# Reordering of the GpSimd stream in the layer-1 gated FP4 feed-forward loop, with the hidden product split into halves

A Trainium2 kernel in raw Bass, reviewed for correctness before it was run.

## The reference

~~~python
import numpy as np
import jax
import jax.numpy as jnp
def _softmax(x, axis=-1):
    return jax.nn.softmax(x, axis=axis)
def _gelu(x):
    return jax.nn.gelu(x, approximate=True)
def _silu(x):
    return jax.nn.silu(x)
def _sigmoid(x):
    return jax.nn.sigmoid(x)
def _layernorm(x, axis=-1, eps=1e-05):
    m = jnp.mean(x, axis=axis, keepdims=True)
    v = jnp.var(x, axis=axis, keepdims=True)
    return (x - m) / jnp.sqrt(v + eps)
def _scatter_add(tgt, idx, src, axis=0):
    return tgt.at[idx].add(src)
def _segment_sum(src, seg, n):
    return jax.ops.segment_sum(src, seg, n)
kernel_name = 'mk_recurrent_d2_jaxref_r8_05c400'
def setup_inputs(seed: int=0):
    np.random.seed(seed)
    _w = jnp.asarray
    def _L0_attn_setup():
        import jax, jax.numpy as jnp
        import numpy as np
        D_MODEL, D_QKV, N_HEADS = (128, 64, 16)
        key = jax.random.key(seed)
        k_x, k_qkv, k_out = jax.random.split(key, 3)
        X = jax.random.normal(k_x, (2, 256, D_MODEL), dtype=jnp.float32)
        W_qkv = jax.random.normal(k_qkv, (D_MODEL, 3 * D_QKV * N_HEADS), dtype=jnp.float32) * D_MODEL ** (-0.5)
        W_out = jax.random.normal(k_out, (D_QKV * N_HEADS, D_MODEL), dtype=jnp.float32) * (D_QKV * N_HEADS) ** (-0.5)
        return {'X': X, 'W_qkv': W_qkv, 'W_out': W_out}
    _L0_attn_in = _L0_attn_setup()
    def _L0_ffn_setup():
        import jax, jax.numpy as jnp
        import numpy as np
        TOP_K = 2
        def _mlp(x, w_fc, w_proj):
            return jnp.square(jax.nn.relu(x @ w_fc.T)) @ w_proj.T
        key = jax.random.key(seed)
        ks = jax.random.split(key, 6)
        B, S, D, E = (4, 256, 128, 8)
        d_ff = 4 * D
        x = jax.random.normal(ks[0], (B, S, D), dtype=jnp.float32)
        router_w = jax.random.normal(ks[1], (E, D), dtype=jnp.float32) * 0.02
        w_fc = jax.random.normal(ks[2], (E, d_ff, D), dtype=jnp.float32) * 0.02
        w_proj = jax.random.normal(ks[3], (E, D, d_ff), dtype=jnp.float32) * 0.02
        shared_fc = jax.random.normal(ks[4], (d_ff, D), dtype=jnp.float32) * 0.02
        shared_proj = jax.random.normal(ks[5], (D, d_ff), dtype=jnp.float32) * 0.02
        return {'x': x, 'router_w': router_w, 'w_fc': w_fc, 'w_proj': w_proj, 'shared_fc': shared_fc, 'shared_proj': shared_proj}
    _L0_ffn_in = _L0_ffn_setup()
    def _L1_attn_setup():
        import jax, jax.numpy as jnp
        import numpy as np
        EPS = 1e-06
        def _rmsnorm(x, w):
            x32 = x.astype(jnp.float32)
            n = x32 * jax.lax.rsqrt(jnp.mean(x32 * x32, axis=-1, keepdims=True) + EPS)
            return n.astype(x.dtype) * w
        def _reference_tuple_inner(u, dt, A, Bmat, C, D, norm_w):
            u = _rmsnorm(u, norm_w)
            Bsz, T, _ = u.shape
            dts = jax.nn.sigmoid(dt)
            a = jnp.exp(-dts * jnp.abs(A))
            t = jnp.arange(T, dtype=jnp.float32)
            h = dts[:, None] * a[:, None] ** t[None, :]
            u_proj = jnp.einsum('bti,is->bst', u, Bmat)
            k = jnp.flip(h, axis=1)[:, None, :]
            x = jax.lax.conv_general_dilated(u_proj, k, window_strides=(1,), padding=[(T - 1, T - 1)], dimension_numbers=('NCW', 'OIW', 'NCW'), feature_group_count=u_proj.shape[1])[:, :, :T]
            x = jnp.transpose(x, (0, 2, 1))
            y = jnp.einsum('bts,so->bto', x, C) + D
            return (y, x[:, -1])
        key = jax.random.key(seed)
        ks = jax.random.split(key, 8)
        I, S, O = (128, 64, 128)
        Bsz, T = (4, 256)
        return {'u': jax.random.normal(ks[0], (Bsz, T, I), dtype=jnp.float32), 'dt': jax.random.normal(ks[1], (S,), dtype=jnp.float32), 'A': jax.random.normal(ks[2], (S,), dtype=jnp.float32), 'Bmat': jax.random.normal(ks[3], (I, S), dtype=jnp.float32) / np.sqrt(S), 'C': jax.random.normal(ks[4], (S, O), dtype=jnp.float32) / np.sqrt(S), 'D': jax.random.normal(ks[5], (O,), dtype=jnp.float32), 'norm_w': jnp.ones((I,), dtype=jnp.float32)}
    _L1_attn_in = _L1_attn_setup()
    def _L1_ffn_setup():
        import jax, jax.numpy as jnp
        import numpy as np
        BLOCK = 16
        _GRID = jnp.array([0.0, 0.5, 1.0, 1.5, 2.0, 3.0, 4.0, 6.0], dtype=jnp.float32)
        _MID = jnp.array([0.25, 0.75, 1.25, 1.75, 2.5, 3.5, 5.0], dtype=jnp.float32)
        def fp4_quant_dequant(x):
            shape = x.shape
            xb = x.reshape(shape[:-1] + (shape[-1] // BLOCK, BLOCK))
            scale = jnp.max(jnp.abs(xb), axis=-1, keepdims=True) / 6.0
            scale = jnp.maximum(scale, jnp.float32(1e-12))
            xn = xb / scale
            idx = jnp.searchsorted(_MID, jnp.abs(xn))
            q = _GRID[idx] * jnp.sign(xn) * scale
            return q.reshape(shape)
        def fp4_linear(x, w):
            xq = fp4_quant_dequant(x)
            wq = fp4_quant_dequant(w)
            return jnp.einsum('bsk,nk->bsn', xq, wq)
        key = jax.random.key(seed)
        k1, k2, k3, k4 = jax.random.split(key, 4)
        H, I = (128, 352)
        x = jax.random.normal(k1, (4, 512, H), dtype=jnp.float32)
        w_gate = jax.random.normal(k2, (I, H), dtype=jnp.float32) * 0.02
        w_up = jax.random.normal(k3, (I, H), dtype=jnp.float32) * 0.02
        w_down = jax.random.normal(k4, (H, I), dtype=jnp.float32) * 0.02
        return {'x': x, 'w_gate': w_gate, 'w_up': w_up, 'w_down': w_down}
    _L1_ffn_in = _L1_ffn_setup()
    _d = {'L0_attn_X': _L0_attn_in['X'], 'L0_attn_W_qkv': _L0_attn_in['W_qkv'], 'L0_attn_W_out': _L0_attn_in['W_out'], 'L0_ffn_router_w': _L0_ffn_in['router_w'], 'L0_ffn_w_fc': _L0_ffn_in['w_fc'], 'L0_ffn_w_proj': _L0_ffn_in['w_proj'], 'L0_ffn_shared_fc': _L0_ffn_in['shared_fc'], 'L0_ffn_shared_proj': _L0_ffn_in['shared_proj'], 'L1_attn_dt': _L1_attn_in['dt'], 'L1_attn_A': _L1_attn_in['A'], 'L1_attn_Bmat': _L1_attn_in['Bmat'], 'L1_attn_C': _L1_attn_in['C'], 'L1_attn_D': _L1_attn_in['D'], 'L1_attn_norm_w': _L1_attn_in['norm_w'], 'L1_ffn_w_gate': _L1_ffn_in['w_gate'], 'L1_ffn_w_up': _L1_ffn_in['w_up'], 'L1_ffn_w_down': _L1_ffn_in['w_down']}
    _x0 = _d['L0_attn_X']
    _d['L0_attn_X'] = jax.random.normal(jax.random.fold_in(jax.random.key(seed), 1), (4, 1024, 128), dtype=_x0.dtype)
    del _x0
    return _d
def reference(L0_attn_X, L0_attn_W_qkv, L0_attn_W_out, L0_ffn_router_w, L0_ffn_w_fc, L0_ffn_w_proj, L0_ffn_shared_fc, L0_ffn_shared_proj, L1_attn_dt, L1_attn_A, L1_attn_Bmat, L1_attn_C, L1_attn_D, L1_attn_norm_w, L1_ffn_w_gate, L1_ffn_w_up, L1_ffn_w_down):
    def _L0_attn_ref(X, W_qkv, W_out):
        import jax, jax.numpy as jnp
        import numpy as np
        D_MODEL, D_QKV, N_HEADS = (128, 64, 16)
        b, s, _ = X.shape
        h, d = (N_HEADS, D_QKV)
        scale = d ** 0.5
        qkv = X @ W_qkv
        qkv = qkv.reshape(b, s, h, d, 3)
        q, k, v = (qkv[..., 0], qkv[..., 1], qkv[..., 2])
        scores = jnp.einsum('bqhd,bkhd->bhqk', q, k) / scale
        weights = jax.nn.softmax(scores, axis=-1)
        attn = jnp.einsum('bhqk,bkhd->bqhd', weights, v)
        return attn.reshape(b, s, h * d) @ W_out
    def _L0_ffn_ref(x, router_w, w_fc, w_proj, shared_fc, shared_proj):
        import jax, jax.numpy as jnp
        import numpy as np
        TOP_K = 2
        def _mlp(x, w_fc, w_proj):
            return jnp.square(jax.nn.relu(x @ w_fc.T)) @ w_proj.T
        B, S, D = x.shape
        E = router_w.shape[0]
        T = B * S
        flat = x.reshape(T, D)
        logits = flat @ router_w.T
        probs = jax.nn.softmax(logits.astype(jnp.float32), axis=-1)
        topk_p, topk_i = jax.lax.top_k(probs, TOP_K)
        topk_w = (topk_p / jnp.maximum(topk_p.sum(-1, keepdims=True), 1e-09)).astype(flat.dtype)
        combine = jnp.zeros((T, E), dtype=flat.dtype)
        combine = combine.at[jnp.arange(T)[:, None], topk_i].add(topk_w)
        out = jnp.zeros_like(flat)
        for e in range(E):
            out = out + _mlp(flat, w_fc[e], w_proj[e]) * combine[:, e:e + 1]
        out = out + _mlp(flat, shared_fc, shared_proj)
        return out.reshape(B, S, D)
    def _L1_attn_ref(u, dt, A, Bmat, C, D, norm_w):
        import jax, jax.numpy as jnp
        import numpy as np
        EPS = 1e-06
        def _rmsnorm(x, w):
            x32 = x.astype(jnp.float32)
            n = x32 * jax.lax.rsqrt(jnp.mean(x32 * x32, axis=-1, keepdims=True) + EPS)
            return n.astype(x.dtype) * w
        def _reference_tuple_inner(u, dt, A, Bmat, C, D, norm_w):
            u = _rmsnorm(u, norm_w)
            Bsz, T, _ = u.shape
            dts = jax.nn.sigmoid(dt)
            a = jnp.exp(-dts * jnp.abs(A))
            t = jnp.arange(T, dtype=jnp.float32)
            h = dts[:, None] * a[:, None] ** t[None, :]
            u_proj = jnp.einsum('bti,is->bst', u, Bmat)
            k = jnp.flip(h, axis=1)[:, None, :]
            x = jax.lax.conv_general_dilated(u_proj, k, window_strides=(1,), padding=[(T - 1, T - 1)], dimension_numbers=('NCW', 'OIW', 'NCW'), feature_group_count=u_proj.shape[1])[:, :, :T]
            x = jnp.transpose(x, (0, 2, 1))
            y = jnp.einsum('bts,so->bto', x, C) + D
            return (y, x[:, -1])
        return _reference_tuple_inner(u, dt, A, Bmat, C, D, norm_w)[0]
    def _L1_ffn_ref(x, w_gate, w_up, w_down):
        import jax, jax.numpy as jnp
        import numpy as np
        BLOCK = 16
        _GRID = jnp.array([0.0, 0.5, 1.0, 1.5, 2.0, 3.0, 4.0, 6.0], dtype=jnp.float32)
        _MID = jnp.array([0.25, 0.75, 1.25, 1.75, 2.5, 3.5, 5.0], dtype=jnp.float32)
        def fp4_quant_dequant(x):
            shape = x.shape
            xb = x.reshape(shape[:-1] + (shape[-1] // BLOCK, BLOCK))
            scale = jnp.max(jnp.abs(xb), axis=-1, keepdims=True) / 6.0
            scale = jnp.maximum(scale, jnp.float32(1e-12))
            xn = xb / scale
            idx = jnp.searchsorted(_MID, jnp.abs(xn))
            q = _GRID[idx] * jnp.sign(xn) * scale
            return q.reshape(shape)
        def fp4_linear(x, w):
            xq = fp4_quant_dequant(x)
            wq = fp4_quant_dequant(w)
            return jnp.einsum('bsk,nk->bsn', xq, wq)
        gate = fp4_linear(x, w_gate)
        y = fp4_linear(x, w_up)
        h = jax.nn.silu(gate) * y
        return fp4_linear(h, w_down)
    x = L0_attn_X
    xn = _layernorm(x, axis=-1)
    s = _L0_attn_ref(xn, L0_attn_W_qkv, L0_attn_W_out)
    g = _silu(_L0_ffn_ref(xn, L0_ffn_router_w, L0_ffn_w_fc, L0_ffn_w_proj, L0_ffn_shared_fc, L0_ffn_shared_proj))
    x = x + s * g
    xn = _layernorm(x, axis=-1)
    s = _L1_attn_ref(xn, L1_attn_dt, L1_attn_A, L1_attn_Bmat, L1_attn_C, L1_attn_D, L1_attn_norm_w)
    g = _silu(_L1_ffn_ref(xn, L1_ffn_w_gate, L1_ffn_w_up, L1_ffn_w_down))
    x = x + s * g
    return x
_drawn_inputs = setup_inputs
def setup_inputs(seed=0):
    import zlib
    import numpy as np
    out = dict(_drawn_inputs(seed))
    spreads = {'L1_attn_norm_w': (1.0, 0.6)}
    factors = {'L0_attn_W_qkv': 8.0,
     'L0_attn_W_out': 8.0,
     'L0_ffn_router_w': 8.0,
     'L0_ffn_w_fc': 8.0,
     'L0_ffn_w_proj': 8.0,
     'L0_ffn_shared_fc': 8.0,
     'L0_ffn_shared_proj': 8.0,
     'L1_attn_dt': 8.0,
     'L1_attn_A': 8.0,
     'L1_attn_Bmat': 7.215,
     'L1_attn_C': 7.166,
     'L1_attn_D': 25.246,
     'L1_ffn_w_gate': 5.873,
     'L1_ffn_w_up': 5.74,
     'L1_ffn_w_down': 5.748}
    for name, (base, spread) in spreads.items():
        noise = np.random.default_rng([zlib.crc32(name.encode()), seed]).standard_normal(out[name].shape)
        drawn = base * np.exp(spread * noise) if base else spread * noise
        out[name] = jnp.asarray(drawn.astype(out[name].dtype))
    for name, factor in factors.items():
        out[name] = (out[name] * factor).astype(out[name].dtype)
    return out
~~~

## The kernel before

This version passed the check below.

Parts that the change does not touch are left out, as marked.

~~~python
import concourse.bass as bass
from concourse import mybir
from contextlib import ExitStack
F32 = mybir.dt.float32
F32R = mybir.dt.float32r
U32 = mybir.dt.uint32
ALU = mybir.AluOpType
ACT = mybir.ActivationFunctionType
AX = mybir.AxisListType
B, T, D = 4, 1024, 128
NT = B * T
P = 128
TILES = NT // P
TPB = T // P
CH = 512
NCH = NT // CH
H, DH = 16, 64
PAIRS = H // 2
E, FF = 8, 512
NE = E + 1
FT = FF // P
S = 64
INNER = 352
IB = [(0, 128), (128, 128), (256, 96)]
BLK = 16
LN_EPS = 1e-5
RMS_EPS = 1e-6
# ... lines 28 to 196 left out
def layer0_experts(nc, ctx, g):
    sb, pb, sem = g.scope(ctx)
    KT = NE * FT
    LAG = 3
    NR, NH, NZ = 3, 4, 4
    NW = 2
# ... lines 203 to 236 left out
    with nc.Block() as block:
# ... lines 238 to 246 left out
        def _(pe):
            pe.wait_ge(sel_done, 1)
            with pe.Fori(0, NCH) as c:
# ... lines 250 to 276 left out
                for k in range(KT + LAG):
                    if k < KT:
                        if k and k % FT == 0:
                            pe.wait_ge(cbs_done, c * NE + k // FT)
                        up(k)
# ... lines 282 to 325 left out
        def _(v):
# ... lines 327 to 334 left out
            with v.Fori(0, NCH) as c:
# ... lines 336 to 350 left out
                for k in range(KT + 1):
# ... lines 352 to 355 left out
                    e = (k - FT - LAG) // FT
                    if k >= FT + LAG and (k - FT - LAG) % FT == 1:
                        mix(e)
                mix(NE - 1)
def layer0_attention(nc, ctx, g):
    sb, pb, sem = g.scope(ctx)
    N = B * PAIRS
    KT = T // P
    STEPS = 2 * KT
    CK = 2 * STEPS
    SCALE = DH ** -0.5
    NM = 8
    K2R = DH + NM
    NPR = 8
    HALVES = 16
    HALF_AT = [3, 3, 3, 1, 3, 3, 0, 0]
    ADDS = 2 * (KT - 1)
# ... lines 373 to 383 left out
    V = [sb(f"V{p}", [P, KT, 2 * DH], F32) for p in range(2)]
# ... lines 385 to 414 left out
    LIST = [("K0", 0, "v"), ("K1", 1, "v"), ("den1", 2, "v"), ("Q0", 3, "v"), ("out1", 4, "v"), ("Q1", 5, "v"),
            ("max1", 6, "v"), ("V0", 7, "a"), ("V1", 8, "a"), ("VT0", 9, "a"), ("den0", 10, "v"), ("VT1", 11, "a"),
            ("out0", 12, "v"), ("max0", 14, "v")]
    FIRST = ["K0", "K1", "Q0", "Q1", "V0", "V1", "VT0", "VT1", "max0"]
    LAST = ["den1", "out1"]
    PLACE = {name: i for i, (name, _, _) in enumerate(LIST)}
    STEP = {step: name for name, step, _ in LIST}
    READER = {name: r for name, _, r in LIST}
    PER = {c: sum(r == c for r in READER.values()) for c in "av"}
    AHEAD = {c: sum(READER[n] == c for n in FIRST) for c in "av"}
    READ = {"a": xa_done, "v": xv_done}
# ... lines 426 to 446 left out
    def half_rows(t):
        at = t % KT
        first = sum(HALF_AT[:at])
        return range(first, first + HALF_AT[at])
    def pairs(eng):
        with eng.Fori(0, N // 2) as i:
            for par in range(2):
                yield i * 2 + par, par
    with nc.Block() as block:
# ... lines 456 to 461 left out
        def _(pe):
# ... lines 463 to 533 left out
            for n, par in pairs(pe):
                b = (n + 1) // PAIRS % B
                for t in range(STEPS):
# ... lines 537 to 551 left out
                    if t in STEP:
                        other(n, par, STEP[t], b)
                    for half in halves[2:]:
                        half_row(*half)
                    if t >= 3 and t % 2:
                        values(n, par, t - 3)
                        values(n, par, t - 2)
# ... lines 559 to 563 left out
        def _(act):
# ... lines 565 to 569 left out
            def read(n, name, par):
                if READER[name] == "v" and name[0] not in "KQ":
                    return
                o = bank(n, name)
# ... lines 574 to 588 left out
                elif name in ("VT0", "VT1"):
                    half = int(name[2])
                    tiles = V[par][:, 4 * half:4 * half + 4, :].rearrange("p t d -> p (t d)")
                    nc.scalar.activation(tiles, o[:, :], ACT.Copy).then_inc(xa_done, 1)
            act.wait_ge(w_in, 48)
# ... lines 594 to 712 left out
QS = 8
MAGIC = 1.5 * 2.0 ** 22
# ... lines 715 to 726 left out
            elif k == 2:
                ins = nc.vector.reciprocal(rs, s)
            elif k == 3:
                ins = nc.vector.scalar_tensor_tensor(val, x, 1.0 - 2.0 ** -23, rs.unsqueeze(2).to_broadcast(wide), ALU.mult, ALU.mult)
            elif k == 4:
                ins = nc.vector.tensor_scalar(m.bitcast(U32), val.bitcast(U32), 0x7F800000, None, ALU.bitwise_and)
            elif k == 5:
                ins = nc.vector.tensor_scalar(m, m, 1.0, MAGIC, ALU.max, ALU.mult)
            elif k == 6:
                ins = nc.vector.tensor_tensor(val, val, m, ALU.add)
            else:
                ins = nc.vector.tensor_tensor(val, val, m, ALU.subtract)
            ins.then_inc(q_step, 1)
def layer1(nc, ctx, g):
    sb, pb, sem = g.scope(ctx)
    TC = CH // P
    NBX = TC * D // BLK
    NBI = INNER // BLK
    HT = TC // 2
    HALF = T // CH
    PER = 3 * QS
    LAST = NCH - 1
    x1 = sb("x1", [P, TILES, D], F32)
    xn = sb("xn2", [P, TILES, D], F32)
    u = sb("u_tok", [P, TPB, D], F32)
    stats = sb("stats", [P, 2, TPB, 6], F32)
    mv = sb("mean_var", [P, 2, TPB, 2], F32)
    var_eps = sb("var_eps", [P, 2, TPB], F32)
    rstd = sb("rstd2", [P, 2, TPB], F32)
    msq = sb("mean_sq", [P, TPB], F32)
    rrms = sb("rrms", [P, 2, TPB], F32)
    mhalf = sb("mhalf2", [P, TPB], F32)
    eps = sb("rms_eps", [P, TPB], F32)
    uT = sb("uT", [P, T], F32)
    ud = sb("ud", [P, 2, T], F32)
    states = sb("states", [P, 2, T], F32)
    bmat = sb("bmat", [P, S], F32)
    cmat = sb("cmat", [P, D], F32)
    dcol = sb("dcol", [P, 1], F32)
    nw = sb("nw", [P, 1], F32)
    dt = sb("dt", [P, 1], F32)
    acol = sb("acol", [P, 1], F32)
    et = sb("et", [P, 1], F32)
    dts = sb("dts", [P, 1], F32)
    decay = sb("decay", [P, 1], F32)
    w_gu = sb("w_gu", [P, 6, D], F32)
    w_dn = sb("w_dn", [P, INNER], F32)
    wq_gu = sb("wq_gu", [P, 6, D], F32)
    wq_dn = sb("wq_dn", [P, INNER], F32)
    wT_gu = sb("wT_gu", [P, 2 * INNER], F32)
    wT_dn = sb("wT_dn", [P, 3, D], F32)
    def scratch(name, nb):
        return (sb(name + "_s", [P, nb], F32), sb(name + "_rs", [P, nb], F32),
                sb(name + "_val", [P, nb, BLK], F32), sb(name + "_m", [P, nb, BLK], F32))
    q_gu = scratch("q_gu", 6 * D // BLK)
    q_dn = scratch("q_dn", NBI)
    q_x = scratch("q_x", NBX)
    q_h = [scratch(f"q_h{i}", HT * NBI) for i in range(2)]
    xq = sb("xq", [P, TC, D], F32)
    xqT = sb("xqT", [P, CH], F32)
    sg = sb("sg", [P, 2, INNER], F32)
    up = sb("up", [P, 2, INNER], F32)
    h = sb("h", [P, 2, TC, INNER], F32)
    hq = sb("hq", [P, TC, INNER], F32)
    hqT = sb("hqT", [P, 3, CH], F32)
    g1 = sb("g1", [P, CH], F32)
    pr2 = sb("pr2", [P, CH], F32)
    out_t = sb("out_t", [P, TC, D], F32)
    ps_a = pb("ps_a", [P, T])
    ps_b = pb("ps_b", [P, T])
    ps_c = pb("ps_c1", [P, T])
    ps_d = pb("ps_d", [P, T])
    ps_x = ps_a[:, 0:CH]
    ps_gate = [ps_b[:, k * CH:k * CH + INNER] for k in range(2)]
    ps_up = [ps_c[:, k * CH:k * CH + INNER] for k in range(2)]
    ps_h = [ps_d[:, 0:CH], ps_d[:, CH:T], ps_a[:, CH:T]]
    ps_o = ps_d[:, 0:CH]
    x_in = [sem(f"x1_in{b}") for b in range(B)]
    c_in = sem("l1_consts_in")
    w_in = sem("l1_weights_in")
    w_zero = sem("l1_w_zero")
    pr_done = sem("pr_done")
    mh = sem("mh2")
    prT_ready = sem("prT_ready")
    chain = sem("l1_chain")
    x1_done = sem("x1_done")
    var_done = sem("var2_done")
    rstd_step = sem("rstd2_step")
    xn_done = sem("xn2_done")
    u_done = sem("u_done")
    uT_ready = sem("uT_ready")
    uT_done = sem("uT_done")
    up_ready = sem("up_ready")
    ud_done = sem("ud_done")
    scan_done = sem("scan_done")
    y_ready = sem("y_ready")
    y_done = sem("y_done")
    et_done = sem("et_done")
    dts_done = sem("dts_done")
    a_done = sem("a_done")
    q_step = sem("q_step")
    wq_done = sem("wq_done")
    wT_ready = sem("wT_ready")
    wT_done = sem("wT_done")
    xq_done = sem("xq_done")
    xT_ready = sem("xT_ready")
    xqT_done = sem("xqT_done")
    gu_ready = sem("gu_ready")
    sg_done = sem("sg_done")
    h_done = sem("h_done")
    hq_done = sem("hq_done")
    hT_ready = sem("hT_ready")
    hT_done = sem("hT_done")
    dn_ready = sem("dn_ready")
    g1_done = sem("g1_done")
    pr2_done = sem("pr2_done")
    o_ready = sem("o_ready")
    o_done = sem("o_done")
    stored = sem("stored")
    def rows(b):
        return slice(b * TPB, (b + 1) * TPB)
    def blocks(ap):
        return ap.rearrange("p (n k) -> p n k", k=BLK)
    def chunks(body):
        def run(eng):
            body(0)
            body(1)
            with eng.Fori(2, LAST - 1) as c:
                body(c)
            body(LAST - 1)
            body(LAST)
        return run
    def first(c):
        return isinstance(c, int) and c == 0
    def last(c):
        return isinstance(c, int) and c == LAST
    def no_result(c):
        return isinstance(c, int) and c < 2
    def no_input(c):
        return isinstance(c, int) and c >= LAST - 1
    def steps_before(c):
        return 4 * QS + c * PER - (QS if last(c) else 0)
    X_END, A_END, B_END = 2 * QS - 1, 2 * QS, 3 * QS
    with nc.Block() as block:
        @block.sync
        def _(sp):
            sp.wait_ge(w_zero, 1)
            for k, w in enumerate((g.inp["w_gate_d"], g.inp["w_up_d"])):
                for j, (lo, n) in enumerate(IB):
                    sp.dma_start(w_gu[0:n, 3 * k + j, :], w[lo:lo + n, :]).then_inc(w_in, 16)
            sp.dma_start(w_dn[:, :], g.inp["w_down_d"]).then_inc(w_in, 16)
            for b in range(B):
                sp.dma_start(x1[:, rows(b), :], g.inp["X"][b].rearrange("(n p) d -> p n d", p=P)).then_inc(x_in[b], 16)
                if b == 0:
                    for dst, src in ((bmat, g.inp["Bmat_d"]), (cmat, g.inp["C_d"]), (dcol, g.inp["D_d"]), (nw, g.inp["norm_w_d"]), (dt, g.inp["dt_d"]), (acol, g.inp["A_d"])):
                        sp.dma_start(dst[:, :], src).then_inc(c_in, 16)
            with sp.Fori(0, NCH) as c:
                sp.wait_ge(o_done, c + 1)
                dst = g.out[bass.ds(c // HALF, 1), bass.ds(c % HALF * CH, CH), :].rearrange("a (n p) d -> p (a n) d", p=P)
                sp.dma_start(dst, out_t[:, :, :]).then_inc(stored, 16)
            sp.wait_ge(stored, 16 * NCH + 1)
        @block.gpsimd
        def _(pool):
            nc.gpsimd.memset(w_gu[:, :, :], 0.0).then_inc(w_zero, 1)
            nc.gpsimd.memset(mhalf[:, :], -0.5).then_inc(mh, 1)
            nc.gpsimd.memset(eps[:, :], RMS_EPS).then_inc(mh, 1)
            for b in range(B):
                tok = slice(b * T, (b + 1) * T)
                nc.gpsimd.tensor_tensor(g.sT[:, tok], g.sT[:, tok], g.gT[:, tok], ALU.mult).then_inc(pr_done, 1)
            def scaled(out, q):
                s, _, val, _ = q
                nb = val.shape[1]
                return nc.gpsimd.tensor_tensor(out, val[:, :, :], s[:, :].unsqueeze(2).to_broadcast([P, nb, BLK]), ALU.mult)
            pool.wait_ge(q_step, 2 * QS - 1)
            scaled(blocks(wq_gu[:, :, :].rearrange("p j d -> p (j d)")), q_gu).then_inc(wq_done, 1)
            pool.wait_ge(q_step, 2 * QS)
            scaled(blocks(wq_dn[:, :]), q_dn).then_inc(wq_done, 1)
            pool.wait_ge(mh, 2)
            for b in range(B):
                r, m, v = rstd[:, b % 2, :], msq[:, :], mv[:, b % 2, :, 1]
                pool.wait_ge(var_done, b + 1)
                if b >= 2:
                    pool.wait_ge(xn_done, b - 1)
                    pool.wait_ge(u_done, b - 1)
                nc.gpsimd.tensor_tensor(r, var_eps[:, b % 2, :], mhalf[:, :], ALU.pow).then_inc(rstd_step, 1)
                pool.wait_ge(rstd_step, 5 * b + 1)
                nc.gpsimd.tensor_tensor(m, v, r, ALU.mult).then_inc(rstd_step, 1)
                pool.wait_ge(rstd_step, 5 * b + 2)
                nc.gpsimd.tensor_tensor(m, m, r, ALU.mult).then_inc(rstd_step, 1)
                pool.wait_ge(rstd_step, 5 * b + 3)
                nc.gpsimd.tensor_tensor(m, m, eps[:, :], ALU.add).then_inc(rstd_step, 1)
                pool.wait_ge(rstd_step, 5 * b + 4)
                nc.gpsimd.tensor_tensor(rrms[:, b % 2, :], m, mhalf[:, :], ALU.pow).then_inc(rstd_step, 1)
            def gated(c):
                if first(c):
                    pool.wait_ge(y_done, NCH)
                pool.wait_ge(g1_done, c + 1)
                if not first(c):
                    pool.wait_ge(o_ready, c)
                nc.gpsimd.tensor_tensor(pr2[:, :], g.sT[:, bass.ds(c * CH, CH)], g1[:, :], ALU.mult).then_inc(pr2_done, 1)
            def hidden(c):
                for t in range(TC):
                    pool.wait_ge(sg_done, c * TC + t + 1)
                    nc.gpsimd.tensor_tensor(h[:, bass.ds(c % 2, 1), t, :].rearrange("p a i -> p (a i)"),
                                            sg[:, t % 2, :], up[:, t % 2, :], ALU.mult).then_inc(h_done, 1)
            def quantised_input(c, end):
                pool.wait_ge(q_step, end)
                if not first(c):
                    pool.wait_ge(xT_ready, c)
                scaled(xq[:, :, :].rearrange("p t (n k) -> p (t n) k", k=BLK), q_x).then_inc(xq_done, 1)
            quantised_input(0, 3 * QS)
            quantised_input(1, 4 * QS)
            hidden(0)
            def body(c):
                if not first(c):
                    gated(c - 1)
                if not no_input(c):
                    quantised_input(c + 2, steps_before(c) + X_END)
                if not first(c):
                    pool.wait_ge(hT_ready, c)
                for i, end in enumerate((X_END, A_END) if no_input(c) else (A_END, B_END)):
                    pool.wait_ge(q_step, steps_before(c) + end)
                    scaled(hq[:, i * HT:(i + 1) * HT, :].rearrange("p t (n k) -> p (t n) k", k=BLK), q_h[i]).then_inc(hq_done, 1)
                    if i == 0 and not last(c):
                        hidden(c + 1)
            chunks(body)(pool)
            gated(LAST)
        @block.scalar
        def _(act):
            act.wait_ge(c_in, 6 * 16)
            nc.scalar.activation(et[:, :], dt[:, :], ACT.Exp, scale=-1.0).then_inc(et_done, 1)
            act.wait_ge(dts_done, 1)
            nc.scalar.activation(decay[:, :], decay[:, :], ACT.Exp).then_inc(a_done, 1)
            act.wait_ge(wT_ready, 1)
            for k in range(2):
                nc.scalar.activation(wT_gu[:, k * INNER:(k + 1) * INNER], ps_c[:, k * CH:k * CH + INNER], ACT.Copy)
            for j, (lo, n) in enumerate(IB):
                ins = nc.scalar.activation(wT_dn[0:n, j, :], ps_d[0:n, j * P:(j + 1) * P], ACT.Copy)
            ins.then_inc(wT_done, 1)
            def rms_rows(b):
                act.wait_ge(xn_done, b + 1)
                act.wait_ge(rstd_step, 5 * b + 5)
                for t in range(TPB):
                    ins = nc.scalar.activation(u[:, t, :], xn[:, b * TPB + t, :], ACT.Copy, scale=rrms[:, b % 2, t:t + 1])
                ins.then_inc(u_done, 1)
            rms_rows(0)
            for b in range(B):
                act.wait_ge(uT_ready, b + 1)
                nc.scalar.activation(uT[:, :], ps_c[:, :], ACT.Copy, scale=nw[:, 0:1]).then_inc(uT_done, 1)
                if b + 1 < B:
                    rms_rows(b + 1)
                act.wait_ge(up_ready, b + 1)
                r = slice(b % 2 * S, (b % 2 + 1) * S)
                nc.scalar.activation(ud[r, b // 2, :], ps_d[r, :], ACT.Copy, scale=dts[r, 0:1]).then_inc(ud_done, 1)
            def input_T(c):
                act.wait_ge(xT_ready, c + 1)
                nc.scalar.activation(xqT[:, :], ps_x, ACT.Copy).then_inc(xqT_done, 1)
            def gate_up(c):
                for t in range(TC):
                    act.wait_ge(gu_ready, c * TC + t + 1)
                    if not first(c) or t >= 2:
                        act.wait_ge(h_done, c * TC + t - 1)
                    nc.scalar.activation(sg[:, t % 2, :], ps_gate[t % 2], ACT.Silu)
                    nc.scalar.activation(up[:, t % 2, :], ps_up[t % 2], ACT.Copy).then_inc(sg_done, 1)
            def gate(c):
                act.wait_ge(dn_ready, c + 1)
                nc.scalar.activation(g1[:, :], ps_x, ACT.Silu).then_inc(g1_done, 1)
            input_T(0)
            gate_up(0)
            act.wait_ge(prT_ready, B)
            def recurrence():
                for c in range(NCH):
                    act.wait_ge(y_ready, c + 1)
                    nc.scalar.activation(g.sT[:, c * CH:(c + 1) * CH], ps_h[c % 2], ACT.Identity, bias=dcol[:, 0:1]).then_inc(y_done, 1)
            def body(c):
                if not first(c):
                    gate(c - 1)
                if not last(c):
                    input_T(c + 1)
                    gate_up(c + 1)
                if first(c):
                    recurrence()
                act.wait_ge(hT_ready, c + 1)
                for j, (lo, n) in enumerate(IB):
                    ins = nc.scalar.activation(hqT[0:n, j, :], ps_h[j][0:n, :], ACT.Copy)
                ins.then_inc(hT_done, 1)
            chunks(body)(act)
            gate(LAST)
        @block.vector
        def _(v):
            n = 0
            def step(ins):
                nonlocal n
                n += 1
                ins.then_inc(chain, 1)
                v.wait_ge(chain, n)
            v.sem_inc(stored, 1)
            v.wait_ge(w_in, 7 * 16)
            quantise(nc, v, q_step, 0, [(blocks(w_gu[:, :, :].rearrange("p j d -> p (j d)")), *(a[:] for a in q_gu)),
                                        (blocks(w_dn[:, :]), *(a[:] for a in q_dn))])
            v.wait_ge(et_done, 1)
            step(nc.vector.tensor_scalar(et[:, :], et[:, :], 1.0, None, ALU.add))
            step(nc.vector.reciprocal(dts[:, :], et[:, :]))
            step(nc.vector.tensor_scalar(acol[:, :].bitcast(U32), acol[:, :].bitcast(U32), 0x7FFFFFFF, None, ALU.bitwise_and))
            step(nc.vector.tensor_tensor(decay[:, :], acol[:, :], dts[:, :], ALU.mult))
            step(nc.vector.tensor_scalar(decay[:, :], decay[:, :], -1.0, None, ALU.mult))
            v.sem_inc(dts_done, 1)
            def moments(b):
                x = x1[:, rows(b), :].rearrange("p n d -> p (n d)")
                v.wait_ge(x_in[b], 16)
                v.wait_ge(prT_ready, b + 1)
                if b >= 2:
                    v.wait_ge(rstd_step, 5 * (b - 2) + 2)
                nc.vector.tensor_tensor(x, (ps_a, ps_b)[b % 2][:, :], x, ALU.add).then_inc(x1_done, 1)
                v.wait_ge(x1_done, b + 1)
                for t in range(TPB):
                    ins = nc.vector.bn_stats(stats[:, b % 2, t, :], x1[:, b * TPB + t, :])
                step(ins)
                for t in range(TPB):
                    ins = nc.vector.bn_aggr(mv[:, b % 2, t, :], stats[:, b % 2, t, :])
                step(ins)
                nc.vector.tensor_scalar(var_eps[:, b % 2, :], mv[:, b % 2, :, 1], LN_EPS, None, ALU.add).then_inc(var_done, 1)
            def normalise(b):
                v.wait_ge(rstd_step, 5 * b + 1)
                for t in range(TPB):
                    i = b * TPB + t
                    ins = nc.vector.tensor_scalar(xn[:, i, :], x1[:, i, :], mv[:, b % 2, t, 0:1], rstd[:, b % 2, t:t + 1],
                                                  ALU.subtract, ALU.mult)
                ins.then_inc(xn_done, 1)
            def input_rows(c):
                return xn[:, bass.ds(c * TC, TC), :].rearrange("p t (n k) -> p (t n) k", k=BLK)
            def states_of(q):
                v.wait_ge(a_done, 1)
                v.wait_ge(ud_done, 2 * q + 2)
                nc.vector.tensor_tensor_scan(states[:, q, :], decay[:, 0:1].to_broadcast([P, T]), ud[:, q, :], 0.0,
                                             ALU.mult, ALU.add).then_inc(scan_done, 1)
            for b in range(B):
                moments(b)
                if b:
                    normalise(b - 1)
                if b == 1:
                    v.wait_ge(xn_done, 1)
                    quantise(nc, v, q_step, 2 * QS, [(input_rows(0), *(a[:] for a in q_x))])
            normalise(B - 1)
            states_of(0)
            v.wait_ge(xq_done, 1)
            quantise(nc, v, q_step, 3 * QS, [(input_rows(1), *(a[:] for a in q_x))])
            v.wait_ge(xn_done, B)
            states_of(1)
            def body(c):
                hA, hB = ((h[:, bass.ds(c % 2, 1), i * HT:(i + 1) * HT, :].rearrange("p a t (n k) -> p (a t n) k", k=BLK),
                           *(a[:] for a in q_h[i])) for i in range(2))
                v.wait_ge(h_done, c * TC + HT)
                if not first(c):
                    v.wait_ge(hq_done, 2 * c - 1)
                if no_input(c):
                    v.wait_ge(h_done, c * TC + TC)
                    v.wait_ge(hq_done, 2 * c)
                    quantise(nc, v, q_step, steps_before(c), [hA, hB])
                else:
                    v.wait_ge(xq_done, c + 2)
                    quantise(nc, v, q_step, steps_before(c), [(input_rows(c + 2), *(a[:] for a in q_x)), hA])
                if not no_input(c):
                    v.wait_ge(h_done, c * TC + TC)
                    if not first(c):
                        v.wait_ge(hq_done, 2 * c)
                    quantise(nc, v, q_step, steps_before(c) + 2 * QS, [hB])
                if not no_result(c):
                    finish(c - 2)
            def finish(c):
                v.wait_ge(o_ready, c + 1)
                v.wait_ge(stored, c * 16 + 1)
                nc.vector.tensor_tensor(out_t[:, :, :].rearrange("p t d -> p (t d)"), ps_o,
                                        x1[:, bass.ds(c * TC, TC), :].rearrange("p t d -> p (t d)"), ALU.add).then_inc(o_done, 1)
            chunks(body)(v)
            finish(LAST - 1)
            finish(LAST)
        @block.tensor
        def _(pe):
            def products(b):
                pe.wait_ge(pr_done, b + 1)
                if b >= 2:
                    pe.wait_ge(x1_done, b - 1)
                for t in range(TPB):
                    tok = slice(b * T + t * P, b * T + (t + 1) * P)
                    ins = nc.tensor.transpose((ps_a, ps_b)[b % 2][:, t * P:(t + 1) * P], g.sT[:, tok], g.ident[:, :])
                ins.then_inc(prT_ready, 1)
            products(0)
            products(1)
            pe.wait_ge(wq_done, 2)
            for k in range(2):
                for j, (lo, n) in enumerate(IB):
                    nc.tensor.transpose(ps_c[:, k * CH + lo:k * CH + lo + n], wq_gu[0:n, 3 * k + j, :], g.ident[0:n, 0:n])
            for j, (lo, n) in enumerate(IB):
                ins = nc.tensor.transpose(ps_d[0:n, j * P:(j + 1) * P], wq_dn[:, lo:lo + n], g.ident[:, :])
            ins.then_inc(wT_ready, 1)
            products(2)
            products(3)
            for b in range(B):
                pe.wait_ge(u_done, b + 1)
                if b:
                    pe.wait_ge(uT_done, b)
                else:
                    pe.wait_ge(c_in, 6 * 16)
                    pe.wait_ge(wT_done, 1)
                for t in range(TPB):
                    ins = nc.tensor.transpose(ps_c[:, t * P:(t + 1) * P], u[:, t, :], g.ident[:, :])
                ins.then_inc(uT_ready, 1)
                pe.wait_ge(uT_done, b + 1)
                if b >= 2:
                    pe.wait_ge(ud_done, b - 1)
                r = slice(b % 2 * S, (b % 2 + 1) * S)
                for k in range(HALF):
                    cols = slice(k * CH, (k + 1) * CH)
                    ins = nc.tensor.matmul(ps_d[r, cols], bmat[:, :], uT[:, cols], start=True, stop=True)
                ins.then_inc(up_ready, 1)
            def input_T(c):
                pe.wait_ge(xq_done, c + 1)
                for t in range(TC):
                    ins = nc.tensor.transpose(ps_x[:, t * P:(t + 1) * P], xq[:, t, :], g.ident[:, :])
                ins.then_inc(xT_ready, 1)
            def gate_up(c):
                pe.wait_ge(xqT_done, c + 1)
                for t in range(TC):
                    if not first(c) or t >= 2:
                        pe.wait_ge(sg_done, c * TC + t - 1)
                    tok = slice(t * P, (t + 1) * P)
                    nc.tensor.matmul(ps_gate[t % 2], xqT[:, tok], wT_gu[:, 0:INNER], start=True, stop=True)
                    nc.tensor.matmul(ps_up[t % 2], xqT[:, tok], wT_gu[:, INNER:2 * INNER], start=True, stop=True).then_inc(gu_ready, 1)
            def token_rows(c):
                pe.wait_ge(pr2_done, c + 1)
                for t in range(TC):
                    ins = nc.tensor.transpose(ps_o[:, t * P:(t + 1) * P], pr2[:, t * P:(t + 1) * P], g.ident[:, :])
                ins.then_inc(o_ready, 1)
# ... lines 1161 to 1172 left out
            def body(c):
                if not first(c):
                    pe.wait_ge(g1_done, c)
                if not last(c):
                    input_T(c + 1)
                    gate_up(c + 1)
                if first(c):
                    recurrence()
                    pe.wait_ge(y_done, NCH)
                if not no_result(c):
                    pe.wait_ge(o_done, c - 1)
                pe.wait_ge(hq_done, 2 * c + 2)
                for j, (lo, n) in enumerate(IB):
                    for t in range(TC):
                        ins = nc.tensor.transpose(ps_h[j][0:n, t * P:(t + 1) * P], hq[:, t, lo:lo + n], g.ident[:, :])
                ins.then_inc(hT_ready, 1)
# ... lines 1189 to 1191 left out
                ins.then_inc(dn_ready, 1)
                if not first(c):
                    token_rows(c - 1)
            chunks(body)(pe)
            pe.wait_ge(o_done, LAST)
            token_rows(LAST)
class Shared:
    def __init__(self, nc):
        self.nc = nc
    def scope(self, ctx):
        nc = self.nc
        def sb(name, shape, dt):
            return ctx.enter_context(nc.sbuf_tensor(name, shape, dt))
        def pb(name, shape):
            return ctx.enter_context(nc.psum_tensor(name, shape, F32))
        def sem(name):
            return ctx.enter_context(nc.semaphore(name))
# ... lines 1209 to 1233 left out
def layouts(np, a):
# ... lines 1235 to 1245 left out
    return {
# ... lines 1247 to 1256 left out
        "dt_d": c(np.tile(a["L1_attn_dt"], 2).reshape(P, 1)),
        "A_d": c(np.tile(a["L1_attn_A"], 2).reshape(P, 1)),
# ... lines 1259 to 1266 left out
def kernel(**inputs):
# ... lines 1268 to 1272 left out
    for name, value in layouts(np, {k: np.asarray(v) for k, v in inputs.items()}).items():
        arrays[f"in_{name}"] = value
        args[name] = nc.dram_tensor(f"in_{name}", value.shape, mybir.dt.from_np(value.dtype), kind="ExternalInput").ap()
    out = nc.dram_tensor("out_x", (B, T, D), F32, kind="ExternalOutput").ap()
# ... lines 1277 to 1280 left out
~~~

## The change

The edit shortens the path through GpSimd in the layer-1 chunk loop. `hidden` now takes a half. Each half of the next chunk's silu(gate)·up product is issued right after the matching half of the current chunk's requantised `hq`, so `hq_done` reaches the tensor engine sooner and the product work fills the gaps. The result multiply `gated(c - 1)` moves from the head of the body to its tail, because its consumer `token_rows(c - 1)` is the last thing the tensor engine does in that trip.

~~~diff
--- before.py
+++ after.py
@@ -923,10 +923,10 @@
                 pool.wait_ge(g1_done, c + 1)
                 if not first(c):
                     pool.wait_ge(o_ready, c)
                 nc.gpsimd.tensor_tensor(pr2[:, :], g.sT[:, bass.ds(c * CH, CH)], g1[:, :], ALU.mult).then_inc(pr2_done, 1)
-            def hidden(c):
-                for t in range(TC):
+            def hidden(c, half):
+                for t in range(half * HT, (half + 1) * HT):
                     pool.wait_ge(sg_done, c * TC + t + 1)
                     nc.gpsimd.tensor_tensor(h[:, bass.ds(c % 2, 1), t, :].rearrange("p a i -> p (a i)"),
                                             sg[:, t % 2, :], up[:, t % 2, :], ALU.mult).then_inc(h_done, 1)
             def quantised_input(c, end):
@@ -935,21 +935,22 @@
                     pool.wait_ge(xT_ready, c)
                 scaled(xq[:, :, :].rearrange("p t (n k) -> p (t n) k", k=BLK), q_x).then_inc(xq_done, 1)
             quantised_input(0, 3 * QS)
             quantised_input(1, 4 * QS)
-            hidden(0)
+            hidden(0, 0)
+            hidden(0, 1)
             def body(c):
-                if not first(c):
-                    gated(c - 1)
                 if not no_input(c):
                     quantised_input(c + 2, steps_before(c) + X_END)
                 if not first(c):
                     pool.wait_ge(hT_ready, c)
                 for i, end in enumerate((X_END, A_END) if no_input(c) else (A_END, B_END)):
                     pool.wait_ge(q_step, steps_before(c) + end)
                     scaled(hq[:, i * HT:(i + 1) * HT, :].rearrange("p t (n k) -> p (t n) k", k=BLK), q_h[i]).then_inc(hq_done, 1)
-                    if i == 0 and not last(c):
-                        hidden(c + 1)
+                    if not last(c):
+                        hidden(c + 1, i)
+                if not first(c):
+                    gated(c - 1)
             chunks(body)(pool)
             gated(LAST)
         @block.scalar
         def _(act):
~~~

## The check

The check is the build for the chip, then a run in the instruction-level simulator with its race detector on. The run must end, and the outputs must be finite and agree with the reference within bounds. The ways it can end:

A. it passes
B. a data race: two accesses to the same memory (SBUF, PSUM or DRAM) that nothing orders, a PSUM bank conflict among them
C. a semaphore race: a wait that different increments can meet, or an increment or clear that is not ordered with a wait and can change what the wait sees
D. deadlock or hang: instructions wait on each other for ever, whether the build finds the cycle, the simulator stops, or the run times out
E. NaN or inf turns up in an output or on the way
F. wrong values: finite, but they differ from the reference by more than the check allows
G. a read of memory that was never written or still holds another tile's data, or an access out of bounds
H. the build refuses the kernel: no space, an operand or instruction that the hardware rules do not allow, or a check of the builder such as low-precision accumulation
I. the chip stops the program with an error

## The review, before the run

Only GpSimd's program order changes in `layer1`. Semaphore totals per trip are the same, so the risk lies in orderings that the old sequence gave without a wait of their own.

**Liveness.**
- `hidden(c+1, 0)` waits for `sg_done` 4(c+1)+1 and +2. `hidden(c+1, 1)` waits for +3 and +4.
- ScalarE's `gate_up(c+1)` at t=2 and t=3 needs `h_done` 4(c+1)+1 and +2. Both come from half 0, so there is no cycle.
- Between the halves GpSimd waits for `steps_before(c) + B_END` (`A_END` in trips 6 and 7). VectorE's `hB` needs only `h_done` 4c+4 and `hq_done` 2c, both from the previous trip.
- PE's `token_rows(c-1)` waits for `pr2_done` c at its tail. The late `gated(c-1)` needs `g1_done` c and `o_ready` c-1, and neither waits for it.
- `finish(c-2)` needs `o_ready` c-1, from PE body(c-1). No cycle was found, including trips 0, 1, 6 and 7.

**`h` (two slots).** `hidden(c+1, i)` overwrites the slot of chunk c-1. It follows a wait on `q_step` beyond `steps_before(c)`, so both quantise passes of c-1 are over. VectorE's waits on `c * TC + HT` and `c * TC + TC` match the halves. Safe.

**`sg`/`up`.** Writes at t wait for the product at t-2, as before. Safe.

**`hq`, `q_h`, `xq`, `q_x`.** The waits on `hT_ready` c, `hq_done` 2c-1 and 2c, `xT_ready` c+2 and `xq_done` c+2 stand, and the increments keep their order. Safe.

**`pr2`.** `gated(c-1)` waits for `o_ready` c-1, after `token_rows(c-2)` has read `pr2`. Safe.

**`g.sT`.** `gated(0)` still waits for `y_done` NCH. Safe.

**`g1` (one buffer, `sb("g1", [P, CH], F32)`).** This place deserves the least trust.
- ScalarE's `gate(c)` writes it after only `act.wait_ge(dn_ready, c + 1)`. GpSimd's `gated(c-1)` reads the previous contents. No semaphore says directly that this read is over: `gate` does not wait on `pr2_done`.
- Before the edit the protection was transitive. `gated(c-1)` came first in GpSimd's body(c), ahead of both `hq` products. PE's `pe.wait_ge(hq_done, 2 * c + 2)` therefore implied that the read was done, and `dn_ready` c+1 followed.
- Now `gated(c-1)` comes after the second `hq_done` increment and after `hidden(c+1, 1)`.
- Take c=1. GpSimd issues hq(1) half 1, bringing `hq_done` to 4, then `hidden(2, 1)`, then `gated(0)`, which reads g1 of chunk 0.
- Meanwhile PE sees `hq_done` 4, transposes and raises `hT_ready` 2. ScalarE copies and PE runs the down projection, raising `dn_ready` 2. ScalarE's `gate(1)` then writes g1.
- Other routes into `gate(1)`: the newest `h_done` ScalarE has waited for is 10, from `hidden(2, 0)`, before hq half 1.
- PE's wait on `pr2_done` 2 in body(2) is later. Its wait on `pr2_done` 1 is in `token_rows(0)`, after the `dn_ready` increment of body(1).
- The `o_done` c-1 wait reaches back only to `gated(c-2)`.
- The elided lines before `dn_ready` have room for the `hT_done` wait and the matmul loop. Nothing visible there orders `pr2`.
- So the read and the write are unordered at every trip from c=1, and also for `gated(LAST-1)` against the final `gate(LAST)`.

The Trainium skill's "Trainium Architecture — The Big Picture" says that engines run in parallel and synchronise only through semaphores, so nothing else closes this gap.

**Timing.** After `hq_done`, GpSimd has two 352-wide products and a 512-wide one, about 2 to 3 µs. The other path has 12 transposes, three 512-wide copies and the down matmuls, probably longer. The values may well come out right in the simulator, but a race detector that checks ordering should still report the pair.

**Numerics, shapes and space.** The arithmetic, slices and allocations are unchanged.

Chances: A 0.08, B 0.85, C 0.01, D 0.02, E 0.005, F 0.02, G 0.005, H 0.005, I 0.005.

Forecast: B

## The result

The version failed with a data race.

~~~text
RaceCondition: Single-core race (core 0)
WRITE(g1) without proper synchronization with prior op READ(g1) which is Pool instruction #1282, but this WRITE is only synchronized with Pool instructions through #1279.
Prior Instruction I-4587 :  PL TensorTensor wait:S[g1_done]>=1 out=[dt.float32@pr2_set:[[512, 128], [1, 512]]] in=[dt.float32@sT_set:[[4096, 128], [1, 512]], dt.float32@g1_set:[[512, 128], [1, 512]]] op=AluOpType.mult  update:S[pr2_done]++1
Current Instruction I-4850 : ACT Activation wait:S[dn_ready]>=R[Activation_Activation_run_fori_4844_i_snap_4847] out=[dt.float32@g1_set:[[512, 128], [1, 512]]] in=[dt.float32@ps_a_set:[[1024, 128], [1, 512]], 0, 1, 0] func=ActivationFunctionType.Silu  update:S[g1_done]++1
~~~

## The repair

A later version passed the same check. Against the failing version:

~~~diff
--- before.py
+++ after.py
@@ -985,18 +985,20 @@
             def gate_up(c):
                 for t in range(TC):
                     act.wait_ge(gu_ready, c * TC + t + 1)
                     if not first(c) or t >= 2:
                         act.wait_ge(h_done, c * TC + t - 1)
                     nc.scalar.activation(sg[:, t % 2, :], ps_gate[t % 2], ACT.Silu)
                     nc.scalar.activation(up[:, t % 2, :], ps_up[t % 2], ACT.Copy).then_inc(sg_done, 1)
             def gate(c):
                 act.wait_ge(dn_ready, c + 1)
+                if not first(c):
+                    act.wait_ge(pr2_done, c)
                 nc.scalar.activation(g1[:, :], ps_x, ACT.Silu).then_inc(g1_done, 1)
             input_T(0)
             gate_up(0)
             act.wait_ge(prT_ready, B)
             def recurrence():
                 for c in range(NCH):
                     act.wait_ge(y_ready, c + 1)
                     nc.scalar.activation(g.sT[:, c * CH:(c + 1) * CH], ps_h[c % 2], ACT.Identity, bias=dcol[:, 0:1]).then_inc(y_done, 1)
             def body(c):
~~~

## Why

**The fault.** `g1` is a single buffer, `g1 = sb("g1", [P, CH], F32)`. ScalarE's `gate(c)` overwrites it and GpSimd's `gated(c)` reads it.

In the failing version `gate(c)` waits only for `act.wait_ge(dn_ready, c + 1)`. Nothing in `gate` asks whether `gated(c-1)` has finished reading the previous chunk.

Before the edit an indirect chain supplied that order. `gated(c - 1)` stood at the head of GpSimd's `body(c)`, before both `hq` products. PE's `pe.wait_ge(hq_done, 2 * c + 2)` therefore also implied that the read of `g1` was over. PE raises `dn_ready` to c+1 only after that wait, and `gate(c)` follows it.

The edit put `gated(c - 1)` behind the second `hq_done` increment. The chain still reaches that increment, but the read is no longer behind it.

**The message.** The read waits for `S[g1_done]>=1` as a constant. That is `gated(0)`, issued in GpSimd's `body(1)`.

The write's `dn_ready` target is a register of a Fori loop, so it is the `gate(c - 1)` inside `eng.Fori(2, LAST - 1)`. The code fixes the trip as c=2, which runs `gate(1)`. From c=3 on, `gate(2)` needs `dn_ready` 3, which PE raises after `token_rows(0)` has waited for `pr2_done` 1, so it cannot race with `gated(0)`.

The checker knows GpSimd only through #1279 while the read is #1282. In `body(1)` the arithmetic instructions at the tail are the second `hq` product, the two products of `hidden(2, 1)`, and `gated(0)`. If separate waits are not numbered, these are #1279 to #1282. The ordering then ends exactly at the product that brings `hq_done` to 4. The numbering rule itself is not shown.

No other path covers the read:
- ScalarE's own `h_done` wait in `gate_up(2)` reaches 10, the last product of `hidden(2, 0)`, which precedes the second `hq` product.
- PE's wait for `pr2_done` 1 is in `token_rows(0)`, which `body(1)` calls after raising `dn_ready` to 2.

By the same reading, every `gate(c)` from c=1 on is unordered with `gated(c-1)`, including `gate(LAST)` with `gated(LAST - 1)`. The tool reports only the first pair.

**The repair.** Two lines in `gate` remove the fault: `if not first(c):` and `act.wait_ge(pr2_done, c)`. `gated(c-1)` raises `pr2_done` to c when its multiply completes, so the wait means the old `g1` has been read. Chunk 0 has no earlier reader, which is why it is skipped. Inside the loop the argument is c-1 with c at least 2, so the skip does not apply there.

This is a cure and not a way to silence the check, because it orders the write directly after the read.

It adds no cycle. `gated(c-1)` needs:
- `g1_done` c, from the previous `gate`;
- `o_ready` c-1, which PE raises in `body(c-1)`;
- the products ahead of it, whose `sg_done` comes from `gate_up(c + 1)`, placed before `gate(c)` in ScalarE's order.

The run of the repaired version ended and passed.

The repair keeps both the later `gated(c - 1)` and the split of `hidden`, so neither fails the check once the wait exists. The split adds two instructions between the increment and the read. By the code, moving `gated` alone would already leave the pair unordered (not run).

**Not settled.** No run shows whether any output value would have been wrong.

## On a chip

It can do harm on a chip: if `dn_ready` arrives before GpSimd finishes its two products and the multiply, `silu` of the next chunk can overwrite `g1` before it is read; `pr2` then takes values of the wrong chunk, and nothing in the code reports it. This rests on the code and on the Trainium skill's "Trainium Architecture — The Big Picture", which says that engines run in parallel and are ordered only by semaphores. How often the write would win is not shown.

## The review in hindsight

The forecast was right, and it named the buffer, the pair and the trip that the tool then reported.

The deciding step was to ask of `g1` which semaphore orders its overwrite after its read. The review found that "`gate` does not wait on `pr2_done`". It then saw that the old protection was transitive, through `gated(c-1)` standing ahead of the `hq` products and PE's `pe.wait_ge(hq_done, 2 * c + 2)`.

It went on to close the other routes with numbers. ScalarE's newest `h_done` is 10, PE's `pr2_done` 1 wait comes after `dn_ready` 2, and the `o_done` wait reaches back only to `gated(c-2)`.

It also kept the order question apart from the timing question. It expected the values might come out right and still chose the race. The timing estimate behind that remark was tested by no run.

## What to carry to other kernels

When an instruction moves past a semaphore increment on its own engine, a wait on that increment no longer implies that the instruction is done. List the buffers the moved instruction reads or writes, and for each find the next conflicting access and the wait that puts it after the moved one; for an SBUF buffer it reads, such as `g1` here, that is the next writer, while in PSUM another engine's read in the same bank and quadrant conflicts too. If that wait was only a chain through some other product's semaphore, give the writer a direct wait on the reader's own completion semaphore, and check that the reader does not in turn wait on that writer, directly or through other engines.
